# A change to a kernel

A Trainium2 kernel in raw Bass for eight cores. Each change is traced through the code before it is run; then its result is given, and at the end why.

## The inputs

From the reference program:

~~~python
kernel_name = 'mk_macaron_d1_jaxref_1024_81f2fd'
~~~

The reference program's inputs, by name, type and shape, before any split over the cores:

~~~text
L0_attn_hidden_states: float32 [8, 2048, 1024]
L0_attn_Wq: float32 [1024, 1024]
L0_attn_Wk: float32 [1024, 1024]
L0_attn_Wv: float32 [1024, 1024]
L0_attn_Wg1: float32 [128, 1024]
L0_attn_Wg2: float32 [1024, 128]
L0_attn_g_norm_weight: float32 [1024]
L0_attn_Wo: float32 [1024, 1024]
L0_ffn_q_w: float32 [1024, 1024]
L0_ffn_k_w: float32 [1024, 1024]
L0_ffn_v_w: float32 [64, 1024, 128]
L0_ffn_o_w: float32 [64, 128, 1024]
L0_ffn_sel_v_w: float32 [64, 1024]
L0_ffn_sel_o_w: float32 [64, 1024]
L0_ffn_route_scale: float32 [1]
~~~

## The kernel

This version passes the check below. Parts that the changes do not touch are left out, as marked.

~~~python
import contextlib
import numpy as np
import concourse.bass as bass
import concourse.mybir as mybir
from concourse.bass_utils import run_bass_kernel_spmd
F32 = mybir.dt.float32
BF16 = mybir.dt.bfloat16
AF = mybir.ActivationFunctionType
ALU = mybir.AluOpType
AX = mybir.AxisListType
T = 2048
D = 1024
H = 8
E = 8
NT = 16
ND = 8
VP = 130
# ... lines 18 to 23 left out
class Signal:
    def __init__(self, handle, step):
        self.handle = handle
        self.step = step
        self.n = 0
    def on(self, instruction):
        instruction.then_inc(self.handle, self.step)
        self.n += 1
        return self.n
class Engine:
# ... lines 34 to 36 left out
    def wait_ge(self, signal, count):
        if count > self.past.get(id(signal), 0):
            self.past[id(signal)] = count
            self.e.wait_ge(signal.handle, count * signal.step)
# ... lines 41 to 43 left out
COMPUTE_SIGNALS = (
    "cast",
# ... lines 46 to 52 stand in the diff
    "ke", "kcp", "ksc", "kcy", "klz", "kiz", "qm",
    "sc_ps", "ptm", "kt_ps", "ktt", "oc_ps", "st_ps", "spb", "gb", "og", "gnws",
# ... lines 55 to 57 left out
DMA_SIGNALS = ("ident_in", "const_in", "stg0", "stg1", "stg2", "stg3", "stg4", "stg5", "gsc0", "gsc1", "gbc", "y_out")
class Pieces:
# ... lines 60 to 62 left out
    def add(self, name, pieces):
        first = len(self.all)
# ... lines 65 to 69 left out
def head_slices(din_t, dst, dst0, h):
    out = []
    for g in range(2):
        v = din_t.ap().rearrange("p (c j) -> p c j", c=ND)
        out.append((v[:, g * 4:(g + 1) * 4, h * 128:(h + 1) * 128],
                    dst[:, dst0 + g * 512:dst0 + (g + 1) * 512].rearrange("p (c j) -> p c j", c=4)))
    return out
def columns(din_t, col0, ncols, dst, dst0):
    return [(din_t.ap()[:, col0 + i * 512:col0 + (i + 1) * 512],
             dst[:, dst0 + i * 512:dst0 + (i + 1) * 512]) for i in range(ncols // 512)]
NSL = H * 4
# ... lines 81 to 91 stand in the diff
    h, q4 = n // 4, n % 4
    if n == 0:
        placed = []
# ... lines 95 to 102 stand in the diff
    ahead, close = [], []
    if h + 1 < H:
        if n in (1, 2):
            ahead = [("v", 1, i, eg) for i in range(7 * n - 5, 7 * n + 2) for eg in range(2)]
        elif q4 < 3:
            ahead = [("v", h + 1, i, eg) for i in range((0, 5, 10)[q4], (5, 10, 16)[q4])
                     for eg in range(2)]
        else:
            ahead = [("k", h + 1, g) for g in range(4)] + [("q", h + 1, g) for g in range(3)]
            close = [("q", h + 1, 3)]
    out = [("o", n - 1, j) for j in range(8)] if n > 0 else []
    if not ahead:
        held = [("o", n - 2, j) for j in range(5, 8)] if n > NSL - 4 else []
        placed = list(zip((0, 2, 4), held)) + list(zip((6, 8, 10, 12, 14), out))
    else:
        lead = ahead[:{1: 12, 2: 9}.get(n, 6)]
        rest = ahead[len(lead):]
# ... lines 120 to 123 left out
        placed = [(k * 16 // len(groups), group) for k, group in enumerate(groups)]
    if n > 0:
# ... lines 126 to 131 stand in the diff
def final_groups():
    yield ("o", NSL - 2, 5)
# ... lines 134 to 167 stand in the diff
    nc = bass.Bass("TRN2", target_bir_lowering=False)
    din = {}
    def inp(name, shape, dtype=F32):
        din[name] = nc.dram_tensor(name, list(shape), dtype, kind="ExternalInput")
    inp("x", [128, NT * D])
    inp("wq_t", [128, ND * D]); inp("wk_t", [128, ND * D]); inp("wv_t", [128, ND * D])
    inp("wg1_t", [128, ND * 128]); inp("wg2_t", [128, D]); inp("wo_t", [128, ND * D])
# ... lines 175 to 187 left out
    with stk:
        X = sb("X", 128, NT * D, F32)
        XN = sb("XN", 128, ND * T, BF16)
        ARN = sb("ARN", 128, 16384, BF16)
# ... lines 192 to 195 left out
        QH = sb("QH", 128, T, BF16)
        KH = sb("KH", 128, T, BF16)
        VH = sb("VH", 128, NT * VP, BF16)
        U1 = sb("U1", 128, (T + NT * VP) // 2, F32)
        EXPT = sb("EXPT", 128, 1024, BF16)
        CTXH = sb("CTXH", 128, 1024, BF16)
        GTM = sb("GTM", 128, NT * 64, F32)
# ... lines 203 to 205 left out
        SC2 = sb("SC2", 128, 512, F32)
        LNS = sb("LNS", 128, 64, F32)
# ... lines 208 to 210 left out
        ONESF = sb("ONESF", 128, 1, F32)
        VACC = sb("VACC", 128, 256, F32)
        CTXN = sb("CTXN", 128, 512, BF16)
        ROUTE = sb("ROUTE", 128, 1, F32)
        GNW = sb("GNW", 128, ND, F32)
        PSP = psr("psp", 128, 2048, F32)
        PSB = [PSP[:, i * 512:(i + 1) * 512] for i in range(4)] + [
            psr("psb4", 128, 512, F32)[:, :], psr("psb5", 128, 512, F32)[:, :]]
        CTX = psr("ctx", 128, 1024, F32)
        PBB = [CTX[:, i * 512:(i + 1) * 512].bitcast(BF16) for i in range(2)]
        G1 = KH
        class S:
            pass
        S.x_in = [Signal(stk.enter_context(nc.semaphore(f"x_in{i}")), 16) for i in range(NT)]
        (S.cast, S.ln_var, S.ln_veps, S.ln_lg, S.ln_rstd, S.ln_half, S.ln_nmr, S.ln_xst, S.ln_tp,
# ... lines 226 to 232 stand in the diff
         S.ke, S.kcp, S.ksc, S.kcy, S.klz, S.kiz, S.qm,
         S.sc_ps, S.ptm, S.kt_ps, S.ktt, S.oc_ps, S.st_ps, S.spb, S.gb, S.og, S.gnws,
# ... lines 235 to 237 left out
        S.ident_in, S.const_in, S.stg0, S.stg1, S.stg2, S.stg3, S.stg4, S.stg5, S.gsc0, S.gsc1, S.gbc, S.y_out = (
            Signal(stk.enter_context(nc.semaphore(n)), 16) for n in DMA_SIGNALS)
        S.stg = (S.stg0, S.stg1, S.stg2, S.stg3, S.stg4, S.stg5)
        S.gsc = (S.gsc0, S.gsc1)
# ... lines 242 to 265 left out
        def slot_loads(f, n):
            h, q4 = n // 4, n % 4
# ... lines 268 to 306 left out
        for f in range(2):
            for name in early[f]:
                P.add(name, contents[name])
            for n in range(NSL):
                for name in slot_loads(f, n):
                    P.add(name, contents[name])
            if f == 0:
# ... lines 314 to 320 stand in the diff
            slot = p % 6 if p < FIRST else p % 2
            before = [k for k in range(max(0, p - 6), p) if STAGE[k] == slot]
            STAGE.append(slot)
            LANDED.append(LANDED[before[-1]] + 1 if before else 1)
            USED.append(before[-1] + 1 if before else 0)
        def FH(f, h):
            return f * H + h
        def FHQ(f, h, q4):
            return (f * H + h) * 4 + q4
# ... lines 330 to 345 left out
        RSTD = VACC[:, 48:64]
# ... lines 347 to 375 left out
        GSCR = ARN[:, 0:4096].bitcast(F32)
        OGP = U1[:, 1024:2048].rearrange("p (g e) -> p g e", e=8)
        OGS = GSCR[:, 1024:2048].rearrange("p (g e) -> p g e", e=8)
        OM1 = SC2[:, 192:320]
        OM2 = SC2[:, 320:448]
        def staged(p):
            k = STAGE[p]
# ... lines 383 to 390 stand in the diff
        CTXQ = CTX[:, :].rearrange("p (b c) -> p b c", b=4)
        def DSUM(n):
            return LNS[:, 48 + 4 * (n % 2):52 + 4 * (n % 2)]
        def RDEN(n):
            return LNS[:, 56 + 4 * (n % 2):60 + 4 * (n % 2)]
        def KHB(h):
            return KH[:, :] if h % 2 == 0 else UB[:, NT * VP:NT * VP + T]
# ... lines 398 to 407 left out
        def sp_program(e):
            sp = Engine(e)
# ... lines 410 to 413 left out
            for p in range(len(P.all)):
# ... lines 415 to 417 left out
                if p == FIRST:
                    for nm, dst in (("route", ROUTE), ("onesb", ONESB), ("onesf", ONESF), ("triu", TRIU),
                                    ("gnw", GNW)):
# ... lines 421 to 426 stand in the diff
                gp.wait_ge(S.stg[STAGE[p]], LANDED[p])
                S.cast.on(gp.e.tensor_copy(P.all[p][1], staged(p)))
# ... lines 429 to 431 left out
            def wait_free(name):
                kind = name[0] if isinstance(name, tuple) else name
                if kind == "fv0":
                    h = name[2] - 2
                    if h < 0:
                        gp.wait_ge(S.wo_ps, 32 * name[1])
                    elif h == 0:
                        gp.wait_ge(S.v_ps, (FH(name[1], 0) * NT + NT) * 2)
                    else:
                        gp.wait_ge(S.o_ps, FHQ(name[1], h - 1, 3) * 8 + 8)
                elif kind == "fo0" and name[2] == 0:
                    gp.wait_ge(S.wo_ps, 32 * name[1])
                elif kind == "fo0":
                    gp.wait_ge(S.v_ps, (FH(name[1], name[2]) * NT + NT) * 2)
                elif kind == "qk":
                    gp.wait_ge(S.qk_ps, FH(name[1], name[2]) * 8)
                elif kind == "wg1":
                    gp.wait_ge(S.qk_ps, H * 8)
                elif kind == "gw":
                    gp.wait_ge(S.v_ps, H * 32)
                elif kind == "wo0":
                    gp.wait_ge(S.o_ps, FHQ(0, 6, 3) * 8 + 8)
            def weighted_ones(f, h):
                if h == 0:
                    gp.wait_ge(S.ln_tp, 2 * f * NT + NT)
                else:
# ... lines 458 to 463 stand in the diff
                gp.wait_ge(S.o_eq, f + 1)
                n = S.o_mk.on(gp.e.tensor_scalar(OGS, OGS, 0.0, None, ALU.is_lt))
                gp.wait_ge(S.o_mk, n)
                S.o_mk.on(gp.e.tensor_tensor(OGS, OGS, OGP, ALU.mult))
            def output_gates(f):
                gp.wait_ge(S.o_m2, f + 1)
                S.o_ge.on(gp.e.tensor_tensor(OGS, OGP, spread8(OM2), ALU.subtract))
                gp.wait_ge(S.o_ge, f + 1)
                n = S.o_gp.on(gp.e.tensor_scalar(OGS, OGS, 0.0, None, ALU.is_ge))
                gp.wait_ge(S.o_gp, n)
                n = S.o_gp.on(gp.e.tensor_tensor(OGS, OGS, OGP, ALU.mult))
                gp.wait_ge(S.o_gp, n)
                gp.wait_ge(S.o_w, f * 4 + 4)
                S.ogate.on(gp.e.tensor_tensor(GOTM[:, :].rearrange("p (g e) -> p g e", e=8), OGS,
                                              spread8(OM1), ALU.mult))
            for f in range(2):
                if f == 1:
                    gp.wait_ge(S.vp_ps, NU * 2)
                    cast(("fv0", 1, 0))
                    cast(("fv1", 1, 0))
                    gp.wait_ge(S.gp_ps, NU * 2)
                    cast(("qk", 1, 0))
                    gp.wait_ge(S.oc_ps, NU * 2)
                    gp.wait_ge(S.spb, NU * 4)
# ... lines 488 to 491 left out
                for n in range(NSL):
                    names = slot_loads(f, n)
                    pieces = [p for name in names for p in range(*P.groups[name])]
                    starts = {P.groups[name][0]: name for name in names}
# ... lines 496 to 503 stand in the diff
                        for k, p in enumerate(pieces):
                            if (2 + k * 14 // len(pieces) if n > 1 else k * 16 // len(pieces)) == t2:
# ... lines 506 to 508 left out
                if f == 0:
                    cast("wo1")
                    for idx in range(4, 12):
                        hp, kind = (idx - 4) // 3, (idx - 4) % 3
                        gp.wait_ge((S.kp_ps, S.qp_ps, S.vp_ps)[kind], (hp * 4 + 4) * 2)
                        cast(("gw", idx))
        def pe_program(e):
            pe = Engine(e)
# ... lines 517 to 525 stand in the diff
                pe.wait_ge(S.ident_in, 1)
                pe.wait_ge(S.ln_xst, ln * NT + i + 1)
                pe.wait_bank(freed, b)
                for dc in range(ND):
                    last = pe.e.transpose(norm_bank(ln, i)[:, dc * 128:(dc + 1) * 128],
                                          LNT(ln, i)[:, dc * 128:(dc + 1) * 128], IDT[:, :])
# ... lines 532 to 538 stand in the diff
                for tl in range(4):
                    i = 4 * g + tl
                    for dc in range(ND):
                        last = mm(PSB[b][:, tl * 128:(tl + 1) * 128],
                                  XN[:, dc * T + i * 128:dc * T + (i + 1) * 128],
                                  FSEL[:, dc * 128:(dc + 1) * 128], dc == 0, dc == ND - 1)
# ... lines 545 to 551 stand in the diff
                for dc in range(ND):
                    last = mm(PSB[b], QKW[:, wi * 1024 + dc * 128:wi * 1024 + (dc + 1) * 128],
                              XN[:, dc * T + g * 512:dc * T + (g + 1) * 512], dc == 0, dc == ND - 1)
# ... lines 555 to 561 stand in the diff
                for dc in range(ND):
                    last = mm(PSB[b], XN[:, dc * T + i * 128:dc * T + (i + 1) * 128],
                              w[:, dc * 1024 + eg * 512:dc * 1024 + (eg + 1) * 512], dc == 0, dc == ND - 1)
# ... lines 565 to 571 stand in the diff
                    i = 4 * g + tl
                    last = pe.e.transpose(PSB[b].bitcast(BF16)[0:64, tl * 128:(tl + 1) * 128],
                                          GOTM[:, i * 64:(i + 1) * 64], IDT[:, :])
# ... lines 575 to 581 stand in the diff
                    c = slice(tl * 128, (tl + 1) * 128)
                    last = pe.e.transpose(PSB[b].bitcast(BF16)[:, c], CTXN[:, c], IDT[:, :])
# ... lines 584 to 590 stand in the diff
                pe.wait_ge(S.cast, P.last(("fo1", f, n // 4)))
                pe.wait_bank(freed, b)
                for x in range(E):
                    last = mm(PSB[b], GCTX[:, x * 512 + tl * 128:x * 512 + (tl + 1) * 128],
                              w[:, x * 1024 + dh * 512:x * 1024 + (dh + 1) * 512], x == 0, x == E - 1)
                S.o_ps.on(last)
                freed[b] = (S.o_ev, SL(f, n) * 8 + j + 1)
            def group(f, g):
                if g[0] == "sel":
                    select_gates(f, g[1])
                elif g[0] in ("q", "k"):
                    head_group(f, "qk".index(g[0]), g[1], g[2])
                elif g[0] == "v":
                    expert_group(f, g[1], g[2], g[3])
                elif g[0] == "gt":
                    gate_transposes(f, g[1])
                elif g[0] == "ctx":
                    context_transposes(f, g[1])
                elif g[0] == "o":
                    output_group(f, g[1], g[2])
                elif g[0] == "ln" and g[1][0] == "t" and f == 0:
                    norm_tile(1, int(g[1][1:]))
            def scores(f, r):
                n, t2 = r // NT, r % NT
                h, q4 = n // 4, n % 4
                if h == 0:
                    pe.wait_ge(S.qk0_ev, QK0(f, 1, t2 // 4) + 1)
                    pe.wait_ge(S.qk0_ev, QK0(f, 0, q4) + 1)
                else:
                    pe.wait_ge(S.qk_ev, QKN(f, h, 1, t2 // 4) + 1)
                    pe.wait_ge(S.qk_ev, QKN(f, h, 0, q4) + 1)
# ... lines 622 to 625 left out
            def context(f, r):
                n, t2 = r // NT, r % NT
                h = n // 4
                pe.wait_ge(S.es, f * NSL * NT + r + 1)
                pe.wait_ge(S.vh, FH(f, h) * NT + t2 + 1)
# ... lines 631 to 634 left out
                for b in range(4):
                    last = mm(CTXQ[:, b, 0:129], ES(r)[:, b * 128:(b + 1) * 128],
                              VHB(h)[:, t2 * VP:t2 * VP + 129], t2 == 0 and b % 2 == 0, t2 == NT - 1)
# ... lines 638 to 651 stand in the diff
                for n in range(NSL):
                    placed = slot_groups(n)
                    for t2 in range(NT):
                        r = n * NT + t2
                        if r + 2 < NSL * NT:
# ... lines 657 to 664 left out
            def key_group(u, z):
                hp, q4 = u // 4, u % 4
                pe.wait_ge(S.cast, P.last(("gw", hp * 3)))
                pe.wait_ge(S.ln_xn, NT + 4 * q4 + 4)
# ... lines 669 to 675 left out
            def query_group(u, z):
                hp, q4 = u // 4, u % 4
# ... lines 678 to 685 left out
            def value_group(u, g):
                hp, q4 = u // 4, u % 4
# ... lines 688 to 690 left out
                for tl in range(2):
                    t0 = q4 * 512 + (2 * g + tl) * 128
# ... lines 693 to 697 left out
            def gate_group(u, z):
                hp, q4 = u // 4, u % 4
                h = 2 * hp + z
                pe.wait_ge(S.cast, P.last("wg2"))
                pe.wait_ge(S.g1_ev, q4 + 1)
# ... lines 703 to 723 left out
            def chunk(u, j):
                first = u % 4 == 0 and j == 0
# ... lines 726 to 767 left out
            def output_tile(i):
                if i == 4:
                    squares(NU - 1)
                for dh in range(2):
                    output_job(i, dh)
# ... lines 773 to 800 left out
            def gla():
                for u in range(NU):
# ... lines 803 to 820 left out
                    if more:
                        for g in range(2):
# ... lines 823 to 829 stand in the diff
            ffn(1)
        def act_program(e):
            act = Engine(e)
            def normalize_tile(ln, i):
                act.wait_ge(S.ln_nmr, ln * 4 + i // 4 + 1)
                act.wait_ge(S.ln_tp, ln * NT + max(0, i - (2 if ln == 1 else 3)))
                S.ln_xst.on(act.e.activation(LNT(ln, i), X[:, i * D:(i + 1) * D],
                                             AF.Identity, bias=NMR[:, i:i + 1],
                                             scale=RSTD[:, i:i + 1]))
            def deviation(ln, g):
                rstd = RSTD[:, 4 * g:4 * g + 4]
                act.wait_ge(S.ln_veps, ln * 4 + g + 1)
                S.ln_lg.on(act.e.activation(rstd, rstd, AF.Ln))
# ... lines 843 to 858 stand in the diff
                S.sig.on(act.e.activation(logits, logits, AF.Sigmoid))
            def evict_context(f, n):
                act.wait_ge(S.ctx_ps, SL(f, n) + 1)
                act.wait_ge(S.ct_ps, SL(f, n))
                S.cs.on(act.e.copy(CTXN[:, :].rearrange("p (b c) -> p b c", b=4), CTXQ[:, :, 0:128]))
                act.wait_ge(S.rden, SL(f, n) - 1)
# ... lines 865 to 870 left out
            def spread_gates(f, n):
                h, q4 = n // 4, n % 4
                act.wait_ge(S.gsc[q4 % 2], f * 2 + q4 // 2 + 1)
                act.wait_ge(S.gctx, SL(f, n) * 4)
                act.wait_ge(S.cast, FIRST)
# ... lines 876 to 896 stand in the diff
                        act.wait_ge(S.s_ps, r + 1)
                        S.es.on(act.e.activation(ES(r), BS[r % 2], AF.Exp, scale=SCALE_FFN))
                        if t2 == 1 and n > 0:
                            evict_context(f, n - 1)
                        if n == 0 and t2 in (12, 13):
                            store_gates(f, t2 - 12)
                        if n == 1 and t2 in (1, 2):
# ... lines 904 to 914 stand in the diff
                act.wait_ge(S.kcp, UZ(u - 1, z) + 1)
                act.wait_ge(S.ksc, UZ(u - 1, z) + 1)
                S.ke.on(act.e.activation(KF(z), BA[z], AF.Exp))
# ... lines 918 to 945 left out
            def inverse(q4):
                act.wait_ge(S.iv, q4 + 1)
                S.ivl.on(act.e.activation(INV[:, q4 * 4:(q4 + 1) * 4], INV[:, q4 * 4:(q4 + 1) * 4], AF.Ln))
                act.wait_ge(S.ivl, q4 + 1)
# ... lines 950 to 973 left out
            S.ident_in.on(act.e.dma_start(IDT[:, :], din["ident"].ap()))
            for i in range(1, NT, 2):
                S.x_in[i].on(act.e.dma_start(X[:, i * D:(i + 1) * D], din["x"].ap()[:, i * D:(i + 1) * D]))
            ffn(0)
# ... lines 978 to 988 stand in the diff
            def statistics(ln, i):
                if ln == 0:
                    dve.wait_ge(S.x_in[i], 1)
                elif ln == 1:
                    dve.wait_ge(S.o_ev, FHQ(0, H - 1, i // 4) * 8 + (i % 4) * 2 + 2)
# ... lines 994 to 1012 left out
            def place_tile(ln, i):
                dve.wait_ge(S.ln_tp, ln * NT + i + 1)
                dst = XN.ap().rearrange("p (c t) -> p c t", c=ND)[:, :, i * 128:(i + 1) * 128]
# ... lines 1016 to 1028 left out
            def layernorm(ln):
                for step in NORM_ORDER[ln]:
# ... lines 1031 to 1037 stand in the diff
                dve.wait_ge(S.o_m2, n)
                dve.wait_ge(S.o_w, S.o_w.on(v.tensor_tensor(OM1, OM1, OM2, ALU.add)))
# ... lines 1040 to 1052 stand in the diff
                    v.tensor_tensor(mk, p, m13.to_broadcast([128, 64, 8]), ALU.is_equal)))
                dve.wait_ge(S.g_mk, S.g_mk.on(
                    v.scalar_tensor_tensor(mk, mk, NEG_BIG, p, ALU.mult, ALU.add)))
                dve.wait_ge(S.g_m2, S.g_m2.on(v.reduce_max(m23, mk, AX.X)))
                dve.wait_ge(S.g_f, S.g_f.on(v.tensor_tensor(w, m1, m2, ALU.add)))
                dve.wait_ge(S.g_ge, S.g_ge.on(
                    v.tensor_tensor(ge, p, m23.to_broadcast([128, 64, 8]), ALU.is_ge)))
                dve.wait_ge(S.g_f, S.g_f.on(v.tensor_scalar(w, w, 1e-9, None, ALU.max)))
                n = S.g_gp.on(v.tensor_tensor(ge, ge, p, ALU.mult))
                dve.wait_ge(S.g_f, S.g_f.on(v.reciprocal(w, w)))
# ... lines 1063 to 1081 stand in the diff
                dve.wait_ge(S.vh, FH(f, h) * NT + i)
                dve.wait_ge(S.vgate, f * 2 + i // 8 + 1)
                for step in range(4):
# ... lines 1085 to 1091 stand in the diff
                        else:
                            dve.wait_ge(S.vacc, n + 2 * step + eg - 1)
# ... lines 1094 to 1107 stand in the diff
                    S.gctx.on(v.tensor_tensor(
                        GCTX.rearrange("p (x t) -> p x t", x=E)[:, :, c],
                        ctx[:, c].rearrange("p (o t) -> p o t", o=1).to_broadcast([128, E, 128]),
                        GBC.rearrange("p (x t) -> p x t", x=E)[:, :, c], ALU.mult))
            def out_add(f, n, j):
                ti, dh = (n % 4) * 4 + j // 2, j % 2
# ... lines 1114 to 1124 stand in the diff
                    value_tile(f, g[1], g[2])
# ... lines 1126 to 1139 stand in the diff
                    for _, g in slot_groups(n):
                        group(f, g)
                if f == 1:
                    for g in final_groups():
                        group(f, g)
# ... lines 1145 to 1164 left out
            def sum_squares(u):
                hp, q4 = u // 4, u % 4
# ... lines 1167 to 1191 left out
            def handover():
                S.gnws.on(v.tensor_scalar(GNWS, GNW[:, :], SCALE_GLA, None, ALU.mult))
                for step in HAND_DVE:
                    kind, k = step[0], int(step[1:] or 0)
                    if kind == "o":
                        out_add(0, NSL - 2, k)
# ... lines 1198 to 1204 stand in the diff
                        scan(0, k)
                    elif kind == "q":
# ... lines 1207 to 1251 left out
        with nc.Block() as blk:
            @blk.tensor
            def _(t):
                pe_program(t)
            @blk.vector
            def _(v):
                dve_program(v)
            @blk.scalar
            def _(s):
                act_program(s)
            @blk.gpsimd
            def _(g):
                pool_program(g)
            @blk.sync
            def _(s):
                sp_program(s)
    return nc
def _prep_host(inputs):
# ... lines 1270 to 1301 left out
    sel = np.concatenate([sv, so], axis=0).T
# ... lines 1303 to 1318 left out
~~~

## The check

Each version is built for the chip and then run in the instruction-level simulator with its race detector on. The run must end, and the outputs must be finite and agree with the reference within bounds. A version can fail by a data race, a semaphore race, a deadlock, NaN or inf, wrong values, a read of memory that it has not written, or a refusal by the build. The simulator fills memory that was never written with NaN and refuses most reads of bytes that still belong to an earlier tile. The race detector takes semaphore waits and drains, with what follows from them, as order. Queue order serves between TensorE's matmuls and transposes, except in the row-tile case below; on another engine it does not order a compute instruction's write after an earlier compute instruction's read, whatever the distance. It also counts as data races, when nothing orders them, two engines on one PSUM bank and 32-partition quadrant, reads included; two matmuls from different row tiles of one tiling mode into one bank and quadrant; and two Pool instructions in which different Q7 cores both read or both write the same 16 partitions, the cores being counted from each operand's start partition. A wait on an engine's compute instruction covers its earlier compute instructions. Most reads of SBUF or PSUM bytes last written under another tensor's name are refused, padding included.

## Change 1, to the kernel above

~~~diff
--- before.py
+++ after.py
@@ -46,7 +46,7 @@
     "ln_var", "ln_veps", "ln_lg", "ln_rstd", "ln_half", "ln_nmr", "ln_xst", "ln_tp", "ln_xn",
     "sel_ps", "sel_ev", "sig", "g_m1", "g_eq1", "g_mk", "g_m2", "g_f", "g_ge", "g_gp",
     "o_m1", "o_eq", "o_mk", "o_m2", "o_w", "o_ge", "o_gp",
-    "vgate", "ogate",
+    "v_eq", "v_mk", "v_w", "v_ge", "v_gp", "vgate", "ogate",
     "gt_ps", "gt_ev", "qk_ps", "qk_ev", "qk0_ev", "v_ps", "vacc", "vh", "s_ps", "es", "ctx_ps",
     "vone", "cs", "dcol", "rden", "ct_ps", "gctx", "o_ps", "o_ev",
     "g1_ps", "g1_ev", "kp_ps", "qp_ps", "vp_ps", "gp_ps", "pq_ev", "vev",
@@ -81,11 +81,25 @@
 LAST_HEAD = NSL - 4
 def prologue_groups(g):
     return [("sel", g), ("k", 0, g), ("q", 0, g)]
+def start_groups(f):
+    if f == 1:
+        return [g for k in range(4) for g in prologue_groups(k)]
+    names = {"S": "sel", "k": "k", "q": "q"}
+    return [(names[s[0]],) + ((0,) if s[0] != "S" else ()) + (int(s[1:]),)
+            for s in START_PE if s[0] in names]
 def lead_groups():
     return [("v", 0, i, eg) for i in range(2) for eg in range(2)]
+START_PE = ("t0 w t1 w t2 w t3 w w w w w t4 S0 t5 w t6 w t7 w w w w S1 t8 t9 t10 t11 k0 q0 k1 q1 t12 S2 t13 k2 "
+            "t14 q2 t15 S3 k3 q3").split()
+START_ACT = {
+    0: ("d0 n0 n1 n2 n3 d1 n4 n5 S0 n6 n7 d2 n8 n9 S1 n10 n11 K0 Q0 d3 K1 n12 n13 Q1 n14 S2 n15 g0 K2 Q2 "
+        "S3 g1 K3 Q3").split(),
+    1: ("d0 n0 n1 n2 n3 d1 n4 n5 n6 S0 n7 K0 d2 n8 Q0 n9 n10 n11 S1 d3 K1 n12 Q1 n13 n14 S2 n15 K2 g0 Q2 "
+        "S3 g1 K3 Q3").split(),
+}
 NORM_AHEAD = {
-    NSL - 2: ((7, "s0"), (9, "s1"), (11, "s2"), (13, "s3"), (15, "v0")),
-    NSL - 1: ((3, "h0"), (5, "s4"), (7, "s5"), (8, "t0"), (9, "p0"), (9, "s6"), (10, "t1"), (11, "p1"),
+    NSL - 2: ((5, "s0"), (6, "s1"), (8, "s2"), (10, "s3"), (11, "v0")),
+    NSL - 1: ((0, "h0"), (5, "s4"), (7, "s5"), (8, "t0"), (9, "p0"), (9, "s6"), (10, "t1"), (11, "p1"),
               (11, "s7"), (12, "t2"), (12, "v1"), (13, "p2"), (14, "t3"), (15, "p3")),
 }
 def slot_groups(n):
@@ -95,8 +109,8 @@
         for t2 in range(NT):
             h0, i = (0, t2 + 2) if t2 + 2 < NT else (1, t2 + 2 - NT)
             placed += [(t2, ("v", h0, i, 0)), (t2, ("v", h0, i, 1))]
-            if t2 in (0, 1, 4):
-                placed.append((t2, ("gate", ("om1", "v", "om2")[t2 // 2 + t2 % 2])))
+            if t2 in (0, 2, 4):
+                placed.append((t2, ("gate", ("first", "value", "output")[t2 // 2])))
             if t2 in (9, 10, 13, 14):
                 placed.append((t2, ("gt", (9, 10, 13, 14).index(t2))))
         return placed
@@ -126,6 +140,8 @@
         early = [p for p in placed if p[0] < 1]
         late = [p for p in placed if p[0] >= 1]
         placed = early + [(1, ("ctx", n - 1))] + late
+        if not ahead:
+            placed.append((4, ("ctl", n - 1)))
     for at, step in NORM_AHEAD.get(n, ()):
         placed.append((at, ("ln", step)))
     return sorted(placed, key=lambda p: p[0])
@@ -134,34 +150,35 @@
     yield ("ctx", NSL - 1)
     for j in range(6, 8):
         yield ("o", NSL - 2, j)
+    yield ("ctl", NSL - 1)
     for j in range(8):
         yield ("o", NSL - 1, j)
-def bank_numbers():
+def bank_numbers(f):
     banks = {}
     narrow = 0
-    for group in ([g for k in range(4) for g in prologue_groups(k)] + lead_groups()
+    for group in (start_groups(f) + lead_groups()
                   + [g for n in range(LAST_HEAD) for _, g in slot_groups(n)]):
-        if group[0] != "gate":
+        if group[0] not in ("gate", "ctl"):
             banks[group] = len(banks) % 4
     for group in [g for n in range(LAST_HEAD, NSL) for _, g in slot_groups(n)] + list(final_groups()):
         if group[0] == "ctx":
             banks[group] = 4 if group[1] == NSL - 1 else 2
         elif group[0] == "o" and group[1] == NSL - 1:
             banks[group] = 2 + group[2] % 2
-        elif group[0] != "ln":
+        elif group[0] not in ("ln", "ctl"):
             banks[group] = narrow % 2
             narrow += 1
     return banks
 NU = 16
 NORM_ORDER = {
-    0: ("s0 s1 s2 s3 v0 s4 h0 s5 p0 s6 p1 s7 v1 p2 p3 h1 s8 p4 s9 s10 p5 s11 v2 p6 p7 h2 s12 p8 s13 p9 "
-        "s14 s15 v3 p10 p11 h3 p12 p13 p14 p15").split(),
-    2: ("a4 s0 a5 s1 a6 s2 a7 s3 v0 s4 h0 a8 s5 p0 a9 s6 p1 a10 s7 v1 p2 a11 h1 s8 p3 a12 s9 p4 a13 s10 p5 "
-        "a14 s11 v2 p6 a15 h2 s12 p7 s13 p8 s14 p9 s15 v3 p10 h3 p11 p12 p13 p14 p15").split(),
+    0: ("s0 s1 s2 s3 v0 s4 h0 s5 p0 s6 p1 s7 v1 p2 p3 h1 s8 s9 p4 p5 s10 p6 s11 v2 p7 h2 s12 s13 p8 s14 p9 "
+        "s15 v3 p10 h3 p11 p12 p13 p14 p15").split(),
+    2: ("s0 a4 s1 s2 a5 s3 v0 a6 h0 s4 a7 s5 a8 p0 s6 a9 p1 s7 v1 a10 p2 h1 a11 p3 s8 s9 a12 p4 s10 a13 p5 "
+        "s11 v2 a14 p6 h2 a15 p7 s12 s13 p8 s14 p9 s15 v3 p10 h3 p11 p12 p13 p14 p15").split(),
 }
 HAND_PE = ("o5 c o6 o7 O0 g0 O1 k0 O2 k1 O3 t4 O4 q0 t5 O5 q1 t6 O6 t7 O7 t8 v0 t9 v1 t10 g1 t11 g2 "
            "t12 t13 t14 t15 g3").split()
-HAND_DVE = ("h1 o5 c o6 o7 s8 O0 g0 s9 O1 s10 O2 s11 v2 O3 k0 p4 O4 s12 k1 p5 O5 h2 s13 p6 O6 s14 p7 O7 "
+HAND_DVE = ("h1 o5 c o6 o7 d s8 O0 g0 s9 O1 s10 O2 s11 v2 O3 k0 p4 O4 s12 k1 p5 O5 h2 s13 p6 O6 s14 p7 O7 "
             "s15 v3 p8 h3 p9 p10 e0 g1 p11 e1 q0 q1 g2 p12 p13 p14 p15 g3").split()
 HAND_ACT = ("n4 n5 n6 k0 k1 n7 l0 l1 i0 i1 d2 n8 n9 n10 d3 n11 n12 q n13 n14 n15").split()
 def build_program():
@@ -226,7 +243,7 @@
          S.ln_xn,
          S.sel_ps, S.sel_ev, S.sig, S.g_m1, S.g_eq1, S.g_mk, S.g_m2, S.g_f, S.g_ge, S.g_gp,
          S.o_m1, S.o_eq, S.o_mk, S.o_m2, S.o_w, S.o_ge, S.o_gp,
-         S.vgate, S.ogate,
+         S.v_eq, S.v_mk, S.v_w, S.v_ge, S.v_gp, S.vgate, S.ogate,
          S.gt_ps, S.gt_ev, S.qk_ps, S.qk_ev, S.qk0_ev, S.v_ps, S.vacc, S.vh, S.s_ps, S.es, S.ctx_ps,
          S.vone, S.cs, S.dcol, S.rden, S.ct_ps, S.gctx, S.o_ps, S.o_ev,
          S.g1_ps, S.g1_ev, S.kp_ps, S.qp_ps, S.vp_ps, S.gp_ps, S.pq_ev, S.vev,
@@ -314,7 +331,7 @@
                 P.add("wo1", contents["wo1"])
                 for idx in range(4, 12):
                     P.add(("gw", idx), contents["gw", idx])
-        BANK = bank_numbers()
+        BANK = (bank_numbers(0), bank_numbers(1))
         FIRST = P.last(early[0][-1])
         STAGE, LANDED, USED = [], [], []
         for p in range(len(P.all)):
@@ -383,8 +400,12 @@
             if k < 2:
                 return STG[:, k * 512:(k + 1) * 512]
             return ARN[:, 4096:8192].bitcast(F32)[:, (k - 2) * 512:(k - 1) * 512]
+        VM = [SC2[:, j * 64:(j + 1) * 64] for j in range(3)]
+        VGP = U1[:, 512:1024].rearrange("p (g e) -> p g e", e=8)
+        VGM = GSCR[:, 0:512].rearrange("p (g e) -> p g e", e=8)
+        VGE = GSCR[:, 512:1024].rearrange("p (g e) -> p g e", e=8)
         def spread8(m):
-            return m.rearrange("p (g o) -> p g o", o=1).to_broadcast([128, 128, 8])
+            return m.rearrange("p (g o) -> p g o", o=1).to_broadcast([128, m.shape[1], 8])
         GCTX = ARN[:, 0:4096]
         GBC = ARN[:, 4096:8192]
         BS = PSB[4:6]
@@ -421,6 +442,14 @@
                         S.const_in.on(sp.e.dma_start(dst[:, :], din[nm].ap()))
                 sp.wait_ge(S.cast, USED[p])
                 S.stg[STAGE[p]].on(sp.e.dma_start(staged(p), P.all[p][0]))
+            for i in range(NT - 1):
+                sp.wait_ge(S.o_ev, FHQ(1, H - 1, i // 4) * 8 + (i % 4) * 2 + 2)
+                S.y_out.on(sp.e.dma_start(y.ap()[:, i * D:(i + 1) * D], X[:, i * D:(i + 1) * D]))
+            for dh in range(2):
+                half = slice((NT - 1) * D + dh * 512, (NT - 1) * D + (dh + 1) * 512)
+                sp.wait_ge(S.o_ev, FHQ(1, H - 1, 3) * 8 + 7 + dh)
+                S.y_out.on(sp.e.dma_start(y.ap()[:, half], X[:, half]))
+            sp.wait_ge(S.y_out, NT + 1)
         def pool_program(e):
             gp = Engine(e)
             def cast_piece(p):
@@ -458,6 +487,25 @@
                     gp.wait_ge(S.vgate, f * 2 + 2)
                     gp.wait_ge(S.ogate, f + 1)
                 S.vone.on(gp.e.memset(VHB(h)[:, 0:NT * VP].rearrange("p (i c) -> p i c", i=NT)[:, :, 128:129], 2.0))
+            def mask_values(f):
+                gp.wait_ge(S.g_m1, f * 2 + 2)
+                gp.wait_ge(S.vgate, f * 2 + 1)
+                S.v_eq.on(gp.e.tensor_tensor(VGM, VGP, spread8(VM[0]), ALU.subtract))
+                gp.wait_ge(S.v_eq, f + 1)
+                n = S.v_mk.on(gp.e.tensor_scalar(VGM, VGM, 0.0, None, ALU.is_lt))
+                gp.wait_ge(S.v_mk, n)
+                S.v_mk.on(gp.e.tensor_tensor(VGM, VGM, VGP, ALU.mult))
+            def later_value_gates(f):
+                gp.wait_ge(S.g_m2, f * 2 + 2)
+                S.v_ge.on(gp.e.tensor_tensor(VGE, VGP, spread8(VM[1]), ALU.subtract))
+                gp.wait_ge(S.v_ge, f + 1)
+                n = S.v_gp.on(gp.e.tensor_scalar(VGE, VGE, 0.0, None, ALU.is_ge))
+                gp.wait_ge(S.v_gp, n)
+                n = S.v_gp.on(gp.e.tensor_tensor(VGE, VGE, VGP, ALU.mult))
+                gp.wait_ge(S.v_gp, n)
+                gp.wait_ge(S.v_w, f * 4 + 4)
+                S.vgate.on(gp.e.tensor_tensor(GTM[:, 512:1024].rearrange("p (g e) -> p g e", e=8), VGE,
+                                              spread8(VM[2]), ALU.mult))
             def mask_largest(f):
                 gp.wait_ge(S.o_m1, f + 1)
                 S.o_eq.on(gp.e.tensor_tensor(OGS, OGP, spread8(OM1), ALU.subtract))
@@ -496,8 +544,10 @@
                     for t2 in range(NT):
                         if n == 0 and t2 == 0:
                             weighted_ones(f, 0)
-                        if n == 0 and t2 == 2:
+                        if n == 0 and t2 == 1:
+                            mask_values(f)
                             mask_largest(f)
+                            later_value_gates(f)
                         if n == 0 and t2 == 6:
                             output_gates(f)
                             weighted_ones(f, 1)
@@ -517,9 +567,8 @@
             freed = {}
             def mm(out, lhsT, rhs, start, stop):
                 return pe.e.matmul(out, lhsT, rhs, start=start, stop=stop, skip_group_check=True)
-            def warm_up():
-                pe.wait_ge(S.ident_in, 1)
-                for _ in range(180):
+            def warm(times):
+                for _ in range(times):
                     mm(PSB[5][:, 0:128], IDT[:, :], IDT[:, :], True, True)
             def norm_tile(ln, i):
                 b = NB(ln, i)
@@ -532,7 +581,7 @@
                 S.ln_tp.on(last)
                 freed[b] = (S.ln_xn, ln * NT + i + 1)
             def select_gates(f, g):
-                b = BANK["sel", g]
+                b = BANK[f]["sel", g]
                 pe.wait_ge(S.cast, P.last(("fsel", f)))
                 pe.wait_ge(S.ln_xn, 2 * f * NT + 4 * g + 4)
                 pe.wait_bank(freed, b)
@@ -545,7 +594,7 @@
                 S.sel_ps.on(last)
                 freed[b] = (S.sel_ev, f * 4 + g + 1)
             def head_group(f, wi, h, g):
-                b = BANK["qk"[wi], h, g]
+                b = BANK[f]["qk"[wi], h, g]
                 pe.wait_ge(S.cast, P.last(("qk", f, h)))
                 pe.wait_ge(S.ln_xn, 2 * f * NT + 4 * g + 4)
                 pe.wait_bank(freed, b)
@@ -555,7 +604,7 @@
                 S.qk_ps.on(last)
                 freed[b] = (S.qk0_ev, QK0(f, wi, g) + 1) if h == 0 else (S.qk_ev, QKN(f, h, wi, g) + 1)
             def expert_group(f, h, i, eg):
-                b = BANK["v", h, i, eg]
+                b = BANK[f]["v", h, i, eg]
                 w = value_weights(f, h)
                 pe.wait_ge(S.cast, P.last((("fv0", "fv1")[eg], f, h)))
                 pe.wait_bank(freed, b)
@@ -565,7 +614,7 @@
                 S.v_ps.on(last)
                 freed[b] = (S.vacc, (FH(f, h) * NT + i) * 8 + 7 + eg)
             def gate_transposes(f, g):
-                b = BANK["gt", g]
+                b = BANK[f]["gt", g]
                 pe.wait_ge(S.ogate, f + 1)
                 pe.wait_bank(freed, b)
                 for tl in range(4):
@@ -575,7 +624,7 @@
                 S.gt_ps.on(last)
                 freed[b] = (S.gt_ev, f * 4 + g + 1)
             def context_transposes(f, n):
-                b = BANK["ctx", n]
+                b = BANK[f]["ctx", n]
                 pe.wait_ge(S.cs, SL(f, n) + 1)
                 pe.wait_bank(freed, b)
                 for tl in range(4):
@@ -584,7 +633,7 @@
                 S.ct_ps.on(last)
                 freed[b] = (S.gctx, SL(f, n) * 4 + 4)
             def output_group(f, n, j):
-                b = BANK["o", n, j]
+                b = BANK[f]["o", n, j]
                 tl, dh = j // 2, j % 2
                 w = output_weights(f, n // 4)
                 pe.wait_ge(S.gctx, SL(f, n) * 4 + tl + 1)
@@ -638,14 +687,30 @@
                 if t2 == NT - 1:
                     S.ctx_ps.on(last)
                     freed[("t", 0)] = freed[("t", 1)] = (S.dcol, SL(f, n) + 1)
+            def start():
+                for step in START_PE:
+                    kind, k = step[0], int(step[1:] or 0)
+                    if kind == "t":
+                        norm_tile(0, k)
+                    elif kind == "S":
+                        select_gates(0, k)
+                    elif kind == "w":
+                        warm(8)
+                    else:
+                        head_group(0, "qk".index(kind), 0, k)
             def ffn(f):
-                for i in range(NT):
-                    if f == 1 and i < 8:
-                        output_tile(i + 8)
-                    norm_tile(2 * f, i)
-                    if i >= 4 and i % 4 < 3:
-                        group(f, prologue_groups(i // 4 - 1)[i % 4])
-                for g in prologue_groups(3) + lead_groups():
+                if f == 0:
+                    start()
+                else:
+                    for i in range(NT):
+                        if i < 8:
+                            output_tile(i + 8)
+                        norm_tile(2, i)
+                        if i >= 4 and i % 4 > 0:
+                            group(1, prologue_groups(i // 4 - 1)[i % 4 - 1])
+                    for g in prologue_groups(3):
+                        group(1, g)
+                for g in lead_groups():
                     group(f, g)
                 scores(f, 0)
                 scores(f, 1)
@@ -823,7 +888,8 @@
                             value_group(u + 1, g)
                 for i in range(8):
                     output_tile(i)
-            warm_up()
+            pe.wait_ge(S.ident_in, 1)
+            warm(220)
             ffn(0)
             handover()
             gla()
@@ -843,16 +909,16 @@
                 act.wait_ge(S.ln_lg, ln * 4 + g + 1)
                 S.ln_rstd.on(act.e.activation(rstd, rstd, AF.Exp, scale=-0.5))
                 act.wait_ge(S.ln_rstd, ln * 4 + g + 1)
-            def evict_group(f, g):
+            def evict_selection(f, g):
                 act.wait_ge(S.sel_ps, f * 4 + g + 1)
                 S.sel_ev.on(act.e.copy(
                     U1[:, 0:2048].rearrange("p (s x) -> p s x", s=2)[:, :, g * 256:(g + 1) * 256].rearrange(
                         "p s (t c) -> p t s c", t=4),
-                    PSB[BANK["sel", g]].rearrange("p (t s c) -> p t s c", t=4, s=2)))
-                for wi in (1, 0):
-                    act.wait_ge(S.qk_ps, f * H * 8 + 2 * g + 2 - wi)
-                    S.qk0_ev.on(act.e.copy((QH, KH)[wi][:, g * 512:(g + 1) * 512],
-                                           PSB[BANK["qk"[wi], 0, g]]))
+                    PSB[BANK[f]["sel", g]].rearrange("p (t s c) -> p t s c", t=4, s=2)))
+            def evict_first_head(f, wi, g):
+                act.wait_ge(S.qk_ps, f * H * 8 + 2 * g + 2 - wi)
+                S.qk0_ev.on(act.e.copy((QH, KH)[wi][:, g * 512:(g + 1) * 512],
+                                       PSB[BANK[f]["qk"[wi], 0, g]]))
             def sigmoid(f, k):
                 act.wait_ge(S.sel_ev, f * 4 + 2 * k + 2)
                 logits = U1[:, 0:2048].rearrange("p (s x) -> p s x", s=2)[:, :, k * 512:(k + 1) * 512]
@@ -876,21 +942,23 @@
                 row = (f * 4 + q4) * 64 + h * 8
                 run = gsc.ap()[row:row + 8, :].rearrange("x t -> (x t)")
                 S.gbc.on(act.e.dma_start(GBC, run.partition_broadcast(128)))
+            def start(f):
+                for step in START_ACT[f]:
+                    kind, k = step[0], int(step[1:])
+                    if kind == "d":
+                        deviation(2 * f, k)
+                    elif kind == "n":
+                        normalize_tile(2 * f, k)
+                    elif kind == "S":
+                        evict_selection(f, k)
+                    elif kind == "g":
+                        sigmoid(f, k)
+                    else:
+                        evict_first_head(f, "QK".index(kind), k)
             def ffn(f):
-                for g in range(4):
-                    deviation(2 * f, g)
-                    normalize_tile(2 * f, 4 * g)
-                    normalize_tile(2 * f, 4 * g + 1)
-                    if g == 3 or (f, g) == (0, 2):
-                        evict_group(f, g - 2)
-                    normalize_tile(2 * f, 4 * g + 2)
-                    normalize_tile(2 * f, 4 * g + 3)
-                    if (f, g) == (1, 1):
-                        evict_group(f, 0)
-                sigmoid(f, 0)
-                evict_group(f, 2)
-                evict_group(f, 3)
-                sigmoid(f, 1)
+                start(f)
+                act.wait_ge(S.const_in, 5)
+                act.e.activation(LNS[:, 0:1], ONESF[:, 0:1], AF.Exp)
                 for n in range(NSL):
                     for t2 in range(NT):
                         r = SL(f, n) * NT + t2
@@ -904,11 +972,13 @@
                             store_gates(f, t2 + 1)
                         if t2 == (8 if n else 14):
                             spread_gates(f, n)
+                        if f == 0 and n == NSL - 2 and t2 == 13:
+                            deviation(1, 0)
                         if f == 0 and n == NSL - 1:
-                            if t2 in (2, 14):
-                                deviation(1, t2 // 14)
-                            if t2 in (5, 7, 9, 12):
-                                normalize_tile(1, (5, 7, 9, 12).index(t2))
+                            if t2 == 14:
+                                deviation(1, 1)
+                            if t2 in (3, 5, 7, 9):
+                                normalize_tile(1, (3, 5, 7, 9).index(t2))
                 evict_context(f, NSL - 1)
             def key_exponential(u, z):
                 act.wait_ge(S.kp_ps, UZ(u, z) + 1)
@@ -978,11 +1048,6 @@
             handover()
             gla()
             ffn(1)
-            for i in range(NT):
-                q4, tl = i // 4, i % 4
-                act.wait_ge(S.o_ev, FHQ(1, H - 1, q4) * 8 + tl * 2 + 2)
-                S.y_out.on(act.e.dma_start(y.ap()[:, i * D:(i + 1) * D], X[:, i * D:(i + 1) * D]))
-            act.wait_ge(S.y_out, NT)
         def dve_program(e):
             dve = Engine(e)
             v = dve.e
@@ -1031,7 +1096,16 @@
                     norm_step(ln, step)
             def largest(f):
                 dve.wait_ge(S.sig, f * 2 + 2)
+                S.g_m1.on(v.reduce_max(VM[0].rearrange("p (g o) -> p g o", o=1), VGP, AX.X))
                 S.o_m1.on(v.reduce_max(OM1.rearrange("p (g o) -> p g o", o=1), OGP, AX.X))
+            def value_weight(f):
+                m1, m2, w = VM
+                dve.wait_ge(S.v_mk, f * 2 + 2)
+                dve.wait_ge(S.g_m2, S.g_m2.on(v.reduce_max(m2.rearrange("p (g o) -> p g o", o=1), VGM, AX.X)))
+                dve.wait_ge(S.v_w, S.v_w.on(v.tensor_tensor(w, m1, m2, ALU.add)))
+                dve.wait_ge(S.v_w, S.v_w.on(v.tensor_scalar(w, w, 1e-9, None, ALU.max)))
+                dve.wait_ge(S.v_w, S.v_w.on(v.reciprocal(w, w)))
+                S.v_w.on(v.tensor_tensor(w, w, ROUTE[:, 0:1].to_broadcast([128, 64]), ALU.mult))
             def output_weight(f):
                 dve.wait_ge(S.o_mk, f * 2 + 2)
                 n = S.o_m2.on(v.reduce_max(OM2.rearrange("p (g o) -> p g o", o=1), OGS, AX.X))
@@ -1040,13 +1114,13 @@
                 dve.wait_ge(S.o_w, S.o_w.on(v.tensor_scalar(OM1, OM1, 1e-9, None, ALU.max)))
                 dve.wait_ge(S.o_w, S.o_w.on(v.reciprocal(OM1, OM1)))
                 S.o_w.on(v.tensor_tensor(OM1, OM1, ROUTE[:, 0:1].to_broadcast([128, 128]), ALU.mult))
-            def value_gates(f, k):
-                dve.wait_ge(S.sig, f * 2 + k + 1)
-                if f == 0 and k == 0:
+            def value_gates(f):
+                dve.wait_ge(S.sig, f * 2 + 1)
+                if f == 0:
                     dve.wait_ge(S.const_in, 5)
                 p, mk, ge = (b[:, :].rearrange("p (g e) -> p g e", e=8) for b in (
-                    U1[:, k * 512:(k + 1) * 512], GSCR[:, 0:512], GSCR[:, 512:1024]))
-                m1, m2, w = (SC2[:, j * 64:(j + 1) * 64] for j in range(3))
+                    U1[:, 0:512], GSCR[:, 0:512], GSCR[:, 512:1024]))
+                m1, m2, w = VM
                 m13, m23, w3 = (m.rearrange("p (g o) -> p g o", o=1) for m in (m1, m2, w))
                 dve.wait_ge(S.g_m1, S.g_m1.on(v.reduce_max(m13, p, AX.X)))
                 dve.wait_ge(S.g_eq1, S.g_eq1.on(
@@ -1063,19 +1137,19 @@
                 dve.wait_ge(S.g_f, S.g_f.on(
                     v.tensor_tensor(w, w, ROUTE[:, 0:1].to_broadcast([128, 64]), ALU.mult)))
                 dve.wait_ge(S.g_gp, n)
-                S.vgate.on(v.tensor_tensor(GTM[:, k * 512:(k + 1) * 512].rearrange("p (g e) -> p g e", e=8), ge,
+                S.vgate.on(v.tensor_tensor(GTM[:, 0:512].rearrange("p (g e) -> p g e", e=8), ge,
                                         w3.to_broadcast([128, 64, 8]), ALU.mult))
             def evict_gates(f, g):
                 dve.wait_ge(S.gt_ps, f * 4 + g + 1)
                 dve.wait_ge(S.gsc[g % 2], f * 2 + g // 2)
                 S.gt_ev.on(v.tensor_copy(GFMH[0:64, (g % 2) * 512:(g % 2 + 1) * 512],
-                                         PSB[BANK["gt", g]].bitcast(BF16)[0:64, 0:512]))
+                                         PSB[BANK[f]["gt", g]].bitcast(BF16)[0:64, 0:512]))
             def evict_head(f, wi, h, g):
                 dve.wait_ge(S.qk_ps, FH(f, h) * 8 + (1 - wi) * 4 + g + 1)
                 dst = QH[:, :] if wi == 0 else KHB(h)
                 if wi == 0:
                     dve.wait_ge(S.s_ps, (SL(f, (h - 1) * 4 + g) + 1) * NT)
-                S.qk_ev.on(v.tensor_copy(dst[:, g * 512:(g + 1) * 512], PSB[BANK["qk"[wi], h, g]]))
+                S.qk_ev.on(v.tensor_copy(dst[:, g * 512:(g + 1) * 512], PSB[BANK[f]["qk"[wi], h, g]]))
             def value_tile(f, h, i):
                 n = (FH(f, h) * NT + i) * 8
                 vacc = (VACC[:, 0:128], VACC[:, 128:256])
@@ -1085,7 +1159,7 @@
                     for eg in range(2):
                         x = eg * 4 + step
                         dve.wait_ge(S.v_ps, (FH(f, h) * NT + i) * 2 + eg + 1)
-                        part = PSB[BANK["v", h, i, eg]][:, step * 128:(step + 1) * 128]
+                        part = PSB[BANK[f]["v", h, i, eg]][:, step * 128:(step + 1) * 128]
                         gcol = GTM[:, i * 64 + h * 8 + x:i * 64 + h * 8 + x + 1]
                         if step == 0:
                             S.vacc.on(v.tensor_scalar(vacc[eg], part, gcol, None, ALU.mult))
@@ -1094,14 +1168,15 @@
                             S.vacc.on(v.scalar_tensor_tensor(vacc[eg], part, gcol, vacc[eg], ALU.mult, ALU.add))
                 dve.wait_ge(S.vacc, n + 8)
                 S.vh.on(v.tensor_tensor(VHB(h)[:, i * VP:i * VP + 128], vacc[0], vacc[1], ALU.add))
-            def gated_context(f, n):
+            def gated_context(f, n, quarters):
                 m = SL(f, n)
-                dve.wait_ge(S.dcol, m + 1)
-                S.rden.on(v.reciprocal(RDEN(n), DSUM(n)))
+                if 0 in quarters:
+                    dve.wait_ge(S.dcol, m + 1)
+                    S.rden.on(v.reciprocal(RDEN(n), DSUM(n)))
                 dve.wait_ge(S.ct_ps, m + 1)
                 dve.wait_ge(S.gbc, m + 1)
-                ctx = PSB[BANK["ctx", n]].bitcast(BF16)
-                for tl in range(4):
+                ctx = PSB[BANK[f]["ctx", n]].bitcast(BF16)
+                for tl in quarters:
                     c = slice(tl * 128, (tl + 1) * 128)
                     if m > 0:
                         dve.wait_ge(S.o_ps, (m - 1) * 8 + 2 * tl + 2)
@@ -1114,11 +1189,11 @@
                 dve.wait_ge(S.rden, SL(f, n) + 1)
                 dve.wait_ge(S.o_ps, SL(f, n) * 8 + j + 1)
                 x = X[:, ti * D + dh * 512:ti * D + (dh + 1) * 512]
-                S.o_ev.on(v.scalar_tensor_tensor(x, PSB[BANK["o", n, j]], RDEN(n)[:, j // 2:j // 2 + 1], x,
+                S.o_ev.on(v.scalar_tensor_tensor(x, PSB[BANK[f]["o", n, j]], RDEN(n)[:, j // 2:j // 2 + 1], x,
                                                ALU.mult, ALU.add))
             def group(f, g):
                 if g[0] == "gate":
-                    {"om1": largest, "om2": output_weight, "v": lambda f: value_gates(f, 1)}[g[1]](f)
+                    {"first": largest, "value": value_weight, "output": output_weight}[g[1]](f)
                 elif g[0] in ("q", "k"):
                     evict_head(f, "qk".index(g[0]), g[1], g[2])
                 elif g[0] == "v" and g[3] == 1:
@@ -1126,14 +1201,16 @@
                 elif g[0] == "gt":
                     evict_gates(f, g[1])
                 elif g[0] == "ctx":
-                    gated_context(f, g[1])
+                    gated_context(f, g[1], range(3 if g[1] >= LAST_HEAD - 1 else 4))
+                elif g[0] == "ctl":
+                    gated_context(f, g[1], range(3, 4))
                 elif g[0] == "o":
                     out_add(f, g[1], g[2])
                 elif g[0] == "ln" and f == 0:
                     norm_step(1, g[1])
             def ffn(f):
                 layernorm(2 * f)
-                value_gates(f, 0)
+                value_gates(f)
                 for g in lead_groups():
                     group(f, g)
                 for n in range(NSL):
@@ -1198,7 +1275,9 @@
                     elif kind == "O":
                         out_add(0, NSL - 1, k)
                     elif kind == "c":
-                        gated_context(0, NSL - 1)
+                        gated_context(0, NSL - 1, range(3))
+                    elif kind == "d":
+                        gated_context(0, NSL - 1, range(3, 4))
                     elif kind == "g":
                         evict_low_rank(k)
                     elif kind == "k":
~~~

### Trace

**Step 1. Hunks in order.**
- Names: five signals `v_eq, v_mk, v_w, v_ge, v_gp`, added at the same place in both lists.
- `start_groups`, `START_PE`, `START_ACT`: prologue order on PE and ACT. `NORM_AHEAD` and `NORM_ORDER` are moved.
- `slot_groups`: gate steps now at t2 0, 2, 4; new `("ctl", n-1)` at t2 4.
- `final_groups`, `HAND_DVE`: `ctl`/`d` carries the fourth context quarter.
- `BANK` is kept per f.
- `VM, VGP, VGM, VGE` name parts of SC2, U1 and GSCR; `spread8` takes its width from m.
- SP: output DMAs, tile 15 in halves.
- Pool: `mask_values`, `later_value_gates`.
- PE: `start`, `warm`. ACT: split evictions, a dummy Exp into LNS[:,0:1], earlier deviation and normalize.
- DVE: `value_weight`, `gated_context(..., quarters)`.

**Step 2. Banks of f=0.** `START_PE` yields S0 S1 k0 q0 k1 q1 S2 k2 q2 S3 k3 q3, so banks 0 1 2 3 0 1 2 3 0 1 2 3. k1 waits for S0's eviction, S2 for K0's, S3 for Q1's, q3 for K2's. ACT runs S0, S1, K0 Q0, K1, Q1, S2, K2 Q2, S3, K3 Q3, so each eviction comes before the one its successor needs. The waits `2 * g + 2 - wi` match the PE order k0 q0 k1 q1 and so on. The qk0_ev order k, q per g is the old one.

**Step 3. Can the f=0 prologue lock?** First trips: n4 needs h1, which in DVE follows p3, hence t3 and n3, all earlier. S0 on ACT needs PE's S0, after t4 (n4 issued) and `ln_xn` 4 (p3). Middle: d2 needs v2, behind p4 to p6, hence n6, issued before d2. PE's S1 needs p7, hence t7 and n7, also before d2. Then n8 needs h2. K0 sits behind t11, and n11 precedes K0. d3 needs v3, behind p9, hence t9. Last: S2 needs p11 and t12, with n12 issued; Q2 is behind t14, S3 behind t15, and n15 precedes both. No cycle.

**Step 4. The f=1 prologue.** PE places S0 after t5, k0 after t6, q0 after t7, S1 after t9, and so on; banks run 0 1 2 3 over S0 k0 q0 S1. ACT has n6 before S0, n7 before K0, n8 before Q0, n11 before S1. n6 asks `ln_tp` 35, n11 asks 40 (t0 to t7). n12 needs h3, after p10, hence t10 with n10 issued. DVE: a8 precedes p0 and PE emits `output_tile(8)` before t0; a12 precedes p4, a15 precedes p7, in step with PE. Each s follows its a: s8 after a8, s12 after a12. The banks in `output_job` are left out, so nothing is claimed for them; the printed order has no loop.

**Step 5. Pool's value gates: sources and counts.** `g_m1` rises twice per f (`value_gates`, `largest`), matching `f * 2 + 2`. `g_m2` is the same. `v_mk` is 2 per f and DVE waits for `f * 2 + 2`. `v_w` is 4 per f: add, max, reciprocal, mult. `v_eq` and `v_ge` are one per f. `vgate` has two engines raising it: is that a semaphore race? Pool's increment follows `gp.wait_ge(S.vgate, f * 2 + 1)`, so DVE's comes first; DVE's next, at f=1, follows its own value_tile wait for 2. Ordered.

**Step 6. Pool's value gates: bytes.** VGM and VGE are DVE's mk and ge; the last DVE reader is the `vgate` instruction, which Pool has waited on. `largest` rewrites VM[0]: its readers were waited through `g_eq1` and `g_f`. `value_weight` rewrites VM[2], read by that `vgate` instruction; DVE has waited `v_mk`, raised by Pool after the `vgate` wait. VGP is written by sigmoid 1; `largest` waits `sig` 2f+2 and Pool waits for its result. Each Pool read after write has its own wait. GTM[512:1024] is read by tiles i ≥ 8, which wait `i // 8 + 1` = 2. GCTX overlays GSCR: DVE first writes it in slot 1, after `gt_ps`, which rests on `ogate`, the last of these Pool steps. Operands are SBUF, [128, 64, 8], and spread8 of a 64-wide slice fits.

**Step 7. Do Pool and DVE lock in slot 0?** Pool at t2 1 needs `first` (DVE t2 0), then `value` (t2 2); it raises v_mk before mask_largest, and `output` at t2 4 needs o_mk, also raised by then. DVE's i=8 tile is at t2 6. Pool's casts of t2 1 now come after the gates, which only delays them. No cycle.

**Step 8. The split context.** `ctl` covers n-1 = 27 to 30 in slots 28 to 31, and `range(3 if g[1] >= LAST_HEAD - 1 ...)` starts at 27, so each quarter is written once. In slot 29, quarters 0 to 2 wait for o(27,5), PE's t2 0; quarter 3 waits for o(27,7), at t2 4, which sorts before ctl. `freed` still asks gctx 4, so bank 2 is not reused early. `spread_gates` at t2 8 waits all four quarters before reloading GBC. At the end, `d` follows o6 and o7 and precedes O0; PE's O6 waits quarter 4. RDEN is written once, under `0 in quarters`.

**Step 9. The earlier LayerNorm 1.** Tile 3 is finished by o(28,7) in slot 30 at t2 4; s0 to s3 are at 5 to 10, v0 at 11. ACT's deviation at 13 waits for v0. DVE's h0 in slot 31 needs only that. normalize 0 at t2 3 needs h0; tile 3 at t2 9 needs `ln_tp` 17, PE's t0 at t2 8, whose input was normalized at t2 3. RSTD lies in VACC, whose value tiles end in slot 26. LNT for ln 1 is left out.

**Step 10. The dummy Exp.** ONESF is loaded under `const_in` 5, which is waited for. The write to LNS[:,0:1] follows ACT's waits through h3, which cover DVE's earlier readers; DVE's later use comes after es, PE and o_ps. DSUM and RDEN start at column 48. It raises nothing, but ACT's next es covers it.

**Step 11. Output.** 15 + 2 DMAs equal `NT + 1`. Half dh of tile 15 waits `+ 7 + dh`, that is j = 6 and 7. Only the full total is waited for.

**Step 12. Warm matmuls.** They write PSB[5] on PE only, after `ident_in`; scores start there later on the same queue with start set.

**Step 13. Weighing.** No fault was found. The riskiest new access is Pool's use of DVE's scratch and its GTM half, closed by `gp.wait_ge(S.vgate, f * 2 + 1)` and value_tile's `i // 8 + 1`. What remains is unseen aliasing of LNT and of the output-job banks. The forecast is a pass.

Verdict before the run: it passes the check (chance of passing: 82 in 100).

### Result

The version passed the check. It also gave the right result on a Trainium2 chip.

## Why change 1 passed

A near version failed with a data race:

~~~text
RaceCondition: Single-core race (core 0)
WRITE(VACC) without proper synchronization with prior op READ(VACC) which is Activation instruction #48, but this WRITE is only synchronized with Activation instructions through #43.
Prior Instruction I-29150 : ACT Activation out=[dt.float32@LNS_set:[[64, 128], [1, 1]]] in=[dt.float32@VACC_set+48:[[256, 128], [1, 1]], 0, 1, 0] func=ActivationFunctionType.Exp 
[cut]
~~~

From that version to this one (the hunks that bear on the fault; 2 others are left out):

~~~diff
--- before.py
+++ after.py
@@ -943,36 +943,21 @@
                 run = gsc.ap()[row:row + 8, :].rearrange("x t -> (x t)")
                 S.gbc.on(act.e.dma_start(GBC, run.partition_broadcast(128)))
-            def start():
-                for step in START_ACT:
+            def start(f):
+                for step in START_ACT[f]:
                     kind, k = step[0], int(step[1:])
                     if kind == "d":
-                        deviation(0, k)
+                        deviation(2 * f, k)
                     elif kind == "n":
-                        normalize_tile(0, k)
+                        normalize_tile(2 * f, k)
                     elif kind == "S":
-                        evict_selection(0, k)
+                        evict_selection(f, k)
                     elif kind == "g":
-                        sigmoid(0, k)
+                        sigmoid(f, k)
                     else:
-                        evict_first_head(0, "QK".index(kind), k)
+                        evict_first_head(f, "QK".index(kind), k)
             def ffn(f):
-                if f == 0:
-                    start()
-                else:
-                    for g in range(4):
-                        deviation(2, g)
-                        normalize_tile(2, 4 * g)
-                        normalize_tile(2, 4 * g + 1)
-                        if g > 1:
-                            evict_group(1, g - 2)
-                        normalize_tile(2, 4 * g + 2)
-                        normalize_tile(2, 4 * g + 3)
-                    sigmoid(1, 0)
-                    evict_group(1, 2)
-                    evict_selection(1, 3)
-                    sigmoid(1, 1)
-                    for wi in (1, 0):
-                        evict_first_head(1, wi, 3)
-                act.e.activation(LNS[:, 0:1], RSTD[:, 0:1], AF.Exp)
+                start(f)
+                act.wait_ge(S.const_in, 5)
+                act.e.activation(LNS[:, 0:1], ONESF[:, 0:1], AF.Exp)
                 for n in range(NSL):
                     for t2 in range(NT):
~~~

The risky spot is the dummy `act.e.activation(LNS[:, 0:1], ONESF[:, 0:1], AF.Exp)`, which raises no semaphore. In the near version it read `RSTD[:, 0:1]`, and `RSTD = VACC[:, 48:64]`. The message names ACT #48 reading VACC at +48, and a write ordered only through #43.

A count fits f = 0: 9 input DMAs, 8 deviation activations, 16 normalizations, 4 S, 8 K/Q and 2 sigmoids make 47, so the Exp is #48. Counting back over `S3 g1 K3 Q3`, Q2 is #43. q2 and the first lead value group both use bank 0, so the write is likely `vacc[0]` in `value_tile`, whose `v_ps` wait reaches only Q2's eviction. The left-out lines are assumed to hold no further ACT instruction, and the near version's start orders, which are not printed, to be those of `START_ACT[0]` and `START_PE`.

The rule, from the check and the message: a write on another engine must be ordered after an earlier read. In this version ONESF is read instead. No printed instruction writes it after its load, one of the five const DMAs awaited by `act.wait_ge(S.const_in, 5)`. VACC therefore has no reader there.

The Pool gates, which share DVE's scratch, hold through `gp.wait_ge(S.vgate, f * 2 + 1)` and the `v_mk` and `v_w` waits. The version also gave the right result on the chip.

The trace in hindsight. The forecast was right. Steps 5 and 6 closed the Pool gates, and step 10 closed the dummy Exp's load and its LNS write. Step 10 did not say that ONESF has no later writer in the printed code, which is what separates it from the near version's RSTD in VACC.

Step 4 rested partly on the left-out `output_job` banks and step 9 on the left-out LNT; both said so. Step 10's claim about DVE's later use of LNS also rested partly on left-out lines. The passing run finds no race in any of these under the check.

To carry over. When an added instruction signals nothing, check for each byte it reads whether a later write on another engine waits for a compute instruction or a drain issued after it on the added instruction's engine; a buffer that aliases a reused accumulator is the place to look.
